# A change to a kernel

A Trainium2 kernel in raw Bass. Each change is traced through the code before it is run; then its result is given, and at the end why.

## The inputs

From the reference program:

~~~python
kernel_name = 'mk_decoder_preln_d1_seqx_r8_14d6cb'
~~~

The reference program's inputs, by name, type and shape:

~~~text
x: float32 [8, 128, 256]
ctx_2048: float32 [8, 128, 256]
L0_attn_W_dq: float32 [256, 128]
L0_attn_W_uq: float32 [128, 224]
L0_attn_W_qr: float32 [128, 32]
L0_attn_W_dkv: float32 [256, 170]
L0_attn_W_ukv: float32 [170, 480]
L0_attn_W_kr: float32 [256, 32]
L0_attn_W_o: float32 [256, 256]
L0_attn_q_ln_w: float32 [128]
L0_attn_q_ln_b: float32 [128]
L0_attn_kv_ln_w: float32 [170]
L0_attn_kv_ln_b: float32 [170]
L0_xattn_Wh: float32 [2, 128, 128]
L0_xattn_wg_w: float32 [256, 256]
L0_xattn_wo_w: float32 [256, 256]
L0_xattn_gn_gamma: float32 [256]
L0_xattn_gn_beta: float32 [256]
L0_ffn_gate_w: float32 [16, 256]
L0_ffn_w_gate_up: float32 [16, 256, 352]
L0_ffn_w_down: float32 [16, 176, 256]
L0_ffn_shared_gate_up: float32 [256, 704]
L0_ffn_shared_down: float32 [352, 256]
~~~

## The kernel

This version passes the check below. Parts that the changes do not touch are left out, as marked.

~~~python
import numpy as np
import concourse.bass as bass
from concourse import mybir
from contextlib import ExitStack
T = 128
B = 8
D = 256
KD = D // 128
H, DH = 16, 16
HN = 14
NOPE = HN * DH
ROPE = (H - HN) * DH
QP = D // 2
KP = 2 * D // 3
KPH = KP // 2
MW = QP + KP + 2 * ROPE
QW = D + ROPE
CH = 4
NC = H // CH
# ... lines 20 to 22 left out
I = 176
# ... lines 24 to 28 left out
LN_EPS, GN_EPS = 1e-5, 1e-3
# ... lines 30 to 35 left out
C_ID, C_ROPE, C_HEAD, C_DECAY = 0, 128, 128 + 4 * DH, 128 + 4 * DH + 8
# ... lines 37 to 73 left out
def decoder_layer(nc, x, x_t, ctx_in, table, table_b, table_r, w_m, w_q, w_kv, w_out, ln_q, ln_kv, wh, wh_t, wg, wo, gn,
# ... lines 75 to 78 left out
    with ctx:
        def sb(name, shape, dt=f32):
            return ctx.enter_context(nc.sbuf_tensor(name, shape, dt))
        def sem(name):
            return ctx.enter_context(nc.semaphore(name))
        ffn_in = nc.dram_tensor("ffn_in", [B * T, D], f32).ap()
        expert_out = nc.dram_tensor("expert_out", [DUMMY + BLOCKS * T, D], f32).ap()
        tab = sb("tab", [128, C_N])
        wm_s = sb("wm_s", [128, KD, MW])
        idf = tab[:, C_ID:C_ID + 128]
        tabr = wm_s[:].rearrange("p k n -> p (k n)")[:, 0:R_N]
# ... lines 90 to 96 stand in the diff
        lnq_s = sb("lnq_s", [128, 2])
        lnkv_s = sb("lnkv_s", [KPH, 2, 2])
        wh_s = sb("wh_s", [128, XH, HD])
        wg_s = sb("wg_s", [128, KD, D])
        wo_s = sb("wo_s", [128, KD, D])
        gn_s = sb("gn_s", [128, KD, 2])
        gate_s = sb("gate_s", [128, KD, 32])
        gu_s = sb("gu_s", [128, KD, E, 2 * I])
        dn_s = sb("dn_s", [IH, 2, E, D])
        sgu_s = sb("sgu_s", [128, KD, 2 * SI])
        x_s = sb("x_s", [128, B, D])
# ... lines 108 to 115 left out
        lat = sb("lat", [128, 2, QP + KP])
        cqT = sb("cqT", [128, 2, T])
        ckvT = sb("ckvT", [KPH, 2, 2, T])
        qk = sb("qk", [128, 2, 2 * D])
# ... lines 120 to 124 left out
        prT = sb("prT", [128, PR, CH, T])
        rden = sb("rden", [128, 2, H])
        den = sb("den", [128, 2, H])
        oT = sb("oT", [128, 2, KD, T])
        xb = sb("xb", [128, 2, D])
        bxT = sb("bxT", [128, 2, KD, T])
        cT = qx_s[:].rearrange("p b k t -> p (b k t)")[:, 0:B * D].rearrange("p (h b t) -> p h b t", h=XH, b=B)
        wht_s, whm_s = bxT[:, 0], bxT[:, 1]
        xTr = gu_s[:, 1, E // 2:, :].rearrange("p e n -> p (e n)")[:, 0:KD * B * T].rearrange(
            "p (k b t) -> p k b t", k=KD, b=B)
# ... lines 135 to 140 stand in the diff
        agp = sb("agp", [128, 2, 2, 2, 2])
# ... lines 142 to 149 stand in the diff
        NX = 3
        XPARTS = [(0, 1), (1, 2), (2, 8)]
        ld_x = [sem(f"ld_x{i}") for i in range(NX)]
        (ld_table, ld_table_b, ld_w_m, ld_w_q, ld_w_kv, ld_ln, ld_w_out, ld_ctx0, ld_ctx1, ld_wh, ld_wh_t,
         ld_wg_wo, ld_gate, ld_shared, ld_gate_up, ld_down) = [sem(n) for n in (
            "ld_table ld_table_b ld_w_m ld_w_q ld_w_kv ld_ln ld_w_out ld_ctx0 ld_ctx1 ld_wh ld_wh_t ld_wg_wo ld_gate "
            "ld_shared ld_gate_up ld_down").split()]
        ld_table_r, ld_identity, ld_x_t = sem("ld_table_r"), sem("ld_identity"), [sem(f"ld_x_t{i}") for i in range(2)]
        ld_decay = sem("ld_decay")
        pe_w_mean, dve_centred, dve_latents = sem("pe_w_mean"), sem("dve_centred"), sem("dve_latents")
        dve_block_hot, act_block_numbers, pool_block_numbers = sem("dve_block_hot"), sem("act_block_numbers"), sem("pool_block_numbers")
        set_ones, set_pool, set_mean = sem("set_ones"), sem("set_pool"), sem("set_mean")
        (pe_latents, pe_latents_T, pe_keys_values, pe_queries, pe_qk_T, pe_scores, pe_probs_T,
         pe_weighed, pe_rden_T, pe_attn_out, pe_x1_T, pe_cross_scores) = [sem(n) for n in (
            "pe_latents pe_latents_T pe_keys_values pe_queries pe_qk_T pe_scores pe_probs_T pe_weighed "
            "pe_rden_T pe_attn_out pe_x1_T pe_cross_scores").split()]
        pe_gates, dve_gates, act_last_gates = sem("pe_gates"), sem("dve_gates"), sem("act_last_gates")
        pe_wh_square, pe_ctx_keys, pe_ctx_values = sem("pe_wh_square"), sem("pe_ctx_keys"), sem("pe_ctx_values")
        chain = sem("chain")
        (dve_x_var, dve_queries, dve_qk_T, dve_row_max, dve_x1, dve_x1_var,
         dve_x1_normed, dve_latents_var, dve_latents_normed, dve_attn_normed, dve_rden) = [sem(n) for n in (
            "dve_x_var dve_queries dve_qk_T dve_row_max dve_x1 dve_x1_var dve_x1_normed "
            "dve_latents_var dve_latents_normed dve_attn_normed dve_rden").split()]
        (act_exp, act_keys_values, act_rden_T, act_probs_T, act_x1_T,
# ... lines 174 to 181 stand in the diff
            "dve_decayed pe_mix dve_mix_var pool_mix_rstd dve_mix_normed pe_mix_T act_mix_T pool_gated "
            "pe_cross_out dve_x2_var pool_x2_rstd dve_ffn_in pe_ffn_in_T act_ffn_in_T pe_logits").split()]
        pe_logits_T, act_logits_T = sem("pe_logits_T"), sem("act_logits_T")
        dve_x2, pe_shared_up = sem("dve_x2"), sem("pe_shared_up")
        (dve_logits, act_router_exp, dve_top2, pe_counts, dve_block_experts) = [sem(n) for n in (
            "dve_logits act_router_exp dve_top2 pe_counts dve_block_experts").split()]
        dve_slot_hot, pe_slot_table, dve_rows, dma_ffn_in = [sem(n) for n in "dve_slot_hot pe_slot_table dve_rows dma_ffn_in".split()]
        act_shared_silu, dve_shared_hidden, pe_shared_down, dve_shared_added = [sem(n) for n in (
            "act_shared_silu dve_shared_hidden pe_shared_down dve_shared_added").split()]
        dma_gathered = [sem(f"dma_gathered{i}") for i in range(RB)]
        dma_scattered = [sem(f"dma_scattered{i}") for i in range(RB)]
        (pe_block_T, dve_block_T, pe_expert_up, act_expert_silu, dve_hidden, pe_hidden_T, act_hidden_T,
         pe_expert_down, act_expert_out) = [sem(n) for n in (
            "pe_block_T dve_block_T pe_expert_up act_expert_silu dve_hidden pe_hidden_T act_hidden_T "
            "pe_expert_down act_expert_out").split()]
        dma_token_outputs = [sem(f"dma_token_outputs{i}") for i in range(B)]
        dve_ring = sem("dve_ring")
        dve_first_sum, dve_second_sum, dma_out = sem("dve_first_sum"), sem("dve_second_sum"), sem("dma_out")
# ... lines 200 to 202 left out
            return flat[:, at:at + cols]
        prr = [pr_s[:].rearrange("p r h t -> p (r h t)"), 0]
        ptr = [prT[:].rearrange("p r h t -> p (r h t)"), 0]
        qtr = [qkT[:].rearrange("p r h t -> p (r h t)"), 0]
        qkr = [qk[:].rearrange("p r t -> p (r t)"), 0]
        aT, atmp = sb("aT", [128, XH, T])[:], sb("atmp", [128, XH, T])[:]
        yh = [xh, xb]
        yT = [xT, bxT]
        zT = [oT, prr[0][:, 0:KD * 2 * T].rearrange("p (k b t) -> p k b t", k=KD, b=2)]
        mix_bank = [0, 6, 7, 1]
# ... lines 213 to 219 stand in the diff
        ffn_bank = lambda q: bank[4 if q < PAIRS - 1 else 2]
        xfT = ck_s
        lgx = carve(qtr, B * E + B)
        lg, second_gap = lgx[:, 0:B * E].rearrange("p (t e) -> p t e", t=B), lgx[:, B * E:]
        exx = carve(qtr, B * E + B)
        ex, second_exp = exx[:, 0:B * E].rearrange("p (t e) -> p t e", t=B), exx[:, B * E:]
        rest = carve(qtr, B * E).rearrange("p (t e) -> p t e", t=B)
        s8 = sb("s8", [128, 8, B])
        oh = carve(qtr, 2 * B * E).rearrange("p (k t e) -> p k t e", k=2, t=B)
        lgT = carve(qtr, 2 * B * E)
# ... lines 230 to 263 left out
        def xpart(b):
            return [i for i, (lo, hi) in enumerate(XPARTS) if lo <= b < hi][0]
        block = ctx.enter_context(nc.Block())
        @block.sync
        def _(sp):
            xv = x.rearrange("b p d -> p b d")
            sp.dma_start(wm_s[:], w_m.rearrange("(k p) n -> p k n", p=128)).then_inc(ld_w_m, 16)
            sp.dma_start(x_s[:, 0:1, :], xv[:, 0:1, :]).then_inc(ld_x[0], 16)
# ... lines 272 to 274 left out
            sp.dma_start(x_s[:, 1:2, :], xv[:, 1:2, :]).then_inc(ld_x[1], 16)
# ... lines 276 to 278 left out
            sp.dma_start(x_s[:, 2:8, :], xv[:, 2:8, :]).then_inc(ld_x[2], 16)
# ... lines 280 to 313 left out
            for t in range(B - 2):
                sp.wait_ge(dve_second_sum, t + 1)
                sp.dma_start(out[t, :, :], x_s[:, t, :]).then_inc(dma_out, 16)
            sp.wait_ge(dve_shared_added, PAIRS)
            sp.dma_start(out[B - 2, :, :], x_s[:, B - 2, :]).then_inc(dma_out, 16)
            for r in range(RB):
                sp.wait_ge(dma_scattered[r], 16 * len(range(r, BLOCKS, RB)))
            sp.wait_ge(dma_out, 16 * B)
        @block.gpsimd
        def _(pool):
            nc.gpsimd.memset(halfpow[:], -0.5).then_inc(set_pool, 1)
            nc.gpsimd.memset(v_s[:], 0.0).then_inc(set_pool, 1)
            pool.wait_ge(set_pool, 2)
            def rsqrt(kind, b, ready, done):
                pool.wait_ge(ready, b + 1)
                nc.gpsimd.tensor_tensor(rs[:, kind, b % 2, :], ve[:, kind, b % 2, :], halfpow[:, 0:1],
# ... lines 330 to 336 stand in the diff
                    pool.wait_ge(pe_rden_T, b)
# ... lines 338 to 345 stand in the diff
                if tiles(i + 2):
                    rsqrt_latent(i + 2)
                if tiles(i - 1):
                    rsqrt(LX1, i - 1, dve_x1_var, pool_x1_rstd)
            spread_rden(B - 1)
            rsqrt(LX1, B - 1, dve_x1_var, pool_x1_rstd)
            def rsqrt_pair(kind, q, ready, done):
                pool.wait_ge(ready, q + 1)
                nc.gpsimd.tensor_tensor(rsp[:, kind, q % 2, :], vep[:, kind, q % 2, :], halfpow[:, 0:2], ALU.pow).then_inc(done, 1)
            def gate_mix(q):
# ... lines 356 to 375 left out
            for k in range(2):
                last = nc.gpsimd.tensor_tensor(num_b[:, 0, k * B:(k + 1) * B, :], num[:, k * B:(k + 1) * B, :],
                                               tabr[:, R_TOK:R_TOK + B].unsqueeze(2).to_broadcast([128, B, BLOCKS]), ALU.mult)
# ... lines 379 to 394 left out
        def _(pe):
            mm, tr = nc.tensor.matmul, nc.tensor.transpose
            def front_project(b):
                pe.wait_ge(ld_x_t[0 if b < 2 else 1], 16)
                if b >= 2:
                    pe.wait_ge(dve_queries, b)
                for k in range(KD):
                    if b == 0:
                        pe.wait_ge(dve_centred, k + 1)
                    last = mm(latent_bank(b)[:, 0:MW], xTr[:, k, b, :], wm_s[:, k, :], start=k == 0, stop=k == KD - 1)
                last.then_inc(pe_latents, 1)
            def weight_mean():
                pe.wait_ge(set_mean, 1)
                pe.wait_ge(ld_w_m, 16)
                for k in range(KD):
                    last = mm(bank[2][:, 0:MW], mean_w[:], wm_s[:, k, :], start=k == 0, stop=k == KD - 1)
                last.then_inc(pe_w_mean, 1)
            def latent_transpose(b):
                pe.wait_ge(dve_latents_normed, b + 1)
                tr(latent_bank(b)[:, 0:T], lat[:, b % 2, 0:QP], idf)
                for k in range(2):
                    last = tr(latent_bank(b)[0:KPH, (k + 1) * T:(k + 2) * T],
# ... lines 417 to 435 stand in the diff
                pe.wait_ge(act_keys_values, b + 1)
                if b == 1:
                    pe.wait_ge(act_ctx_keys, 4)
                if b == 2:
                    pe.wait_ge(act_ctx_values, 4)
                for k in range(4):
                    last = tr(qk_bank(b)[:, k * T:(k + 1) * T], qk[:, b % 2, k * 128:(k + 1) * 128], idf)
                last.then_inc(pe_qk_T, 1)
# ... lines 444 to 449 stand in the diff
                pe.wait_ge(dve_qk_T, b + 1)
                for g in range(2):
                    for r in range(NC):
                        rows = slice(32 * r, 32 * r + 32)
                        last = mm(score_bank(r)[:, g * 2 * T:(g + 1) * 2 * T].rearrange("p (h k) -> p h k", h=2),
                                  qkT[rows, b % 2, g, :], kbd[rows, b % 2, g, :, :], start=False, stop=g == 1,
                                  skip_group_check=True)
                last.then_inc(pe_scores, 1)
            def prob_transpose(n):
# ... lines 459 to 461 left out
                for h in range(CH):
                    last = tr(bank[2][:, h * T:(h + 1) * T], pr_s[:, n % 2, h, :], idf)
                last.then_inc(pe_probs_T, 1)
            def weigh_values(n):
                b, c = n // NC, n % NC
# ... lines 467 to 470 left out
                for h in range(CH):
                    v0 = (4 * half + h) * 2 * DH
                    v0 = VB - DH + v0 if par else v0
                    last = mm(bank[6][2 * DH * h:2 * DH * (h + 1), half * T:(half + 1) * T],
                              v_s[:, b % 3].rearrange("p a n -> p (a n)")[:, v0:v0 + 2 * DH], prT[:, n % PR, h, :],
                              start=c == 0, stop=c == NC - 1, skip_group_check=True)
# ... lines 477 to 479 left out
            def rden_transpose(b):
                pe.wait_ge(pool_rden_spread, b + 1)
                for k in range(KD):
                    last = mm(bank[6][:, (KD + k) * T:(KD + k + 1) * T], rdx[:, k * T:(k + 1) * T], idf,
                              start=False, stop=False, is_transpose=True, skip_group_check=True)
                last.then_inc(pe_rden_T, 1)
            def out_project(b):
                pe.wait_ge(dve_attn_normed, b + 1)
                pe.wait_ge(dve_qk_T, min(b + 3, B))
                if b == B - 2:
                    pe.wait_ge(act_x1_T, b)
                if b == B - 1:
                    pe.wait_ge(act_exp, NC * B - 2)
                for k in range(KD):
                    last = mm(out_bank(b)[:, 0:D], oT[:, b % 2, k, :], wout_s[:, k, :], start=k == 0, stop=k == KD - 1)
# ... lines 495 to 508 stand in the diff
                if b == 0:
                    pe.wait_ge(act_exp, NC * B - 3)
                for h in range(XH):
                    last = mm(bank[7][:, h * T:(h + 1) * T], ck_s[:, h, b, :], qx_s[:, b, XH + h, :],
                              start=b == 0 and h == 0, stop=b == B - 1, skip_group_check=True)
                last.then_inc(pe_cross_scores, 1)
            def wh_square():
                pe.wait_ge(ld_wh_t, 16)
                for h in range(XH):
# ... lines 518 to 526 left out
            def ctx_values(g, j):
                if g == 0:
                    pe.wait_ge(ld_wh, 16)
                    pe.wait_ge(act_ctx_keys, j + 1)
                else:
                    pe.wait_ge(act_keys_values, 3) if j else pe.wait_ge(dve_qk_T, 2)
                for u in range(2):
                    for h in range(XH):
                        last = mm(ctx_value_bank(g, j)[:, u * D + h * HD:u * D + (h + 1) * HD],
                                  cT[:, h, 4 * g + 2 * j + u, :], wh_s[:, h, :], start=True, stop=True)
                last.then_inc(pe_ctx_values, 1)
            def gates(q, m):
                if m == 0:
                    pe.wait_ge(act_x1_T, 2 * q + 2)
# ... lines 541 to 546 left out
            tiles = lambda b: 0 <= b < B
            pe.wait_ge(set_mean, 1)
            for k in range(7):
                mm(bank[7][:, 0:T], mean_w[:], mean_w[:], start=True, stop=True)
            weight_mean()
            wh_square()
            front_project(0)
            front_project(1)
            ctx_keys(0, 0)
            pe.wait_ge(ld_identity, 16)
            latent_transpose(0)
# ... lines 558 to 598 stand in the diff
                if tiles(i - 1):
                    pe.wait_ge(act_rden_T, i)
                    weigh_values(n - 2)
                    weigh_values(n - 1)
                if i == B - 1:
                    gates(2, 0)
                    gates(2, 1)
                if tiles(i + 1):
                    qk_transpose(i + 1)
# ... lines 608 to 631 stand in the diff
            rden_transpose(B - 1)
            cross_transpose(B - 2)
            cross_scores(0)
            cross_scores(1)
            out_project(B - 1)
            for b in range(2, B - 1):
                cross_scores(b)
            cross_transpose(B - 1)
            cross_scores(B - 1)
            gates(3, 0)
# ... lines 642 to 648 left out
            def mix_transpose(q):
# ... lines 650 to 652 left out
                for b in range(2):
                    for k in range(KD):
                        last = tr(bank[2][:, (2 * k + b) * T:(2 * k + b + 1) * T],
                                  yh[q % 2][:, b, k * 128:(k + 1) * 128], idf)
# ... lines 657 to 666 left out
            def ffn_transpose(q):
# ... lines 668 to 670 left out
                elif q:
                    pe.wait_ge(act_ffn_in_T, q)
                for b in range(2):
                    for k in range(KD):
                        last = tr(ffn_bank(q)[:, (2 * k + b) * T:(2 * k + b + 1) * T],
                                  x1_s[:, 2 * q + b, k * 128:(k + 1) * 128], idf)
# ... lines 677 to 685 left out
            def logits_transpose():
                pe.wait_ge(act_logits_T, 1)
                for b in range(2):
                    last = tr(bank[5][:, (2 + b) * T:(3 + b) * T], lgT[:, b * T:(b + 1) * T], idf)
                last.then_inc(pe_logits, 1)
            def shared_up(q, c, halves=(0, 1)):
# ... lines 692 to 695 left out
                elif q:
# ... lines 697 to 714 left out
            def count_pairs():
# ... lines 716 to 718 left out
                for t in range(B - 1):
                    mm(rank[:, (t + 1) * E:].rearrange("p (t e) -> p t e", e=E), onesb[:],
                       mb[:, t:t + 1, :].to_broadcast([128, B - 1 - t, E]), start=t == 0, stop=False,
# ... lines 722 to 736 left out
            def block_transpose(i):
# ... lines 738 to 741 left out
                for k in range(KD):
                    last = tr(bank[6 + i % 2][:, k * T:(k + 1) * T], bx[:, slot, k * 128:(k + 1) * 128], idf)
                last.then_inc(pe_block_T, 1)
            def hidden_transpose(i):
# ... lines 746 to 750 left out
                for k in range(2):
                    last = tr(hidden_bank(i)[0:IH, k * T:(k + 1) * T], bh[:, i % 2, k * IH:(k + 1) * IH], idf)
# ... lines 753 to 851 left out
        def _(act):
            copy = lambda o, i: nc.scalar.activation(o, i, ACT.Copy)
            def exps(n):
                act.wait_ge(dve_row_max, n + 1)
                if n >= 2:
                    act.wait_ge(pe_probs_T, n - 1)
                if n >= 2 * NC and n % NC == 0:
                    act.wait_ge(dve_rden, n // NC - 1)
                for h in range(CH):
                    d0 = n % NC // 2 * 8 + 2 * h + n % 2
                    last = nc.scalar.activation(pr_s[:, n % 2, h, :], score_bank(n)[:, h * T:(h + 1) * T], ACT.Exp,
                                                bias=mx[:, n % 4, h:h + 1], accum_out=den[:, n // NC % 2, d0:d0 + 1])
                last.then_inc(act_exp, 1)
            def kv_out(b):
                act.wait_ge(pe_keys_values, b + 1)
                if b >= 2:
                    act.wait_ge(pe_qk_T, b - 1)
                if b >= 3:
                    act.wait_ge(pe_weighed, NC * (b - 2))
                copy(qk[:, b % 2, D:D + NOPE], bank[3][:, 0:NOPE])
                copy(v_s[:, b % 3, :, 0:VB - DH].rearrange("p a (h e) -> p a h e", h=8)[:, :, :, 0:DH],
                     bank[3][:, NOPE:NOPE + D].rearrange("p (a h d) -> p a h d", a=2, h=8)).then_inc(act_keys_values, 1)
            def rdT_out(b):
                act.wait_ge(pe_rden_T, b + 1)
                if b >= 1:
                    act.wait_ge(dve_attn_normed, b)
                copy(rdT, bank[6][:, KD * T:2 * KD * T]).then_inc(act_rden_T, 1)
            def prT_out(n):
                act.wait_ge(pe_probs_T, n + 1)
                if n >= PR:
                    act.wait_ge(pe_weighed, n - PR + 1)
                copy(prT[:, n % PR, :, :].rearrange("p k t -> p (k t)"), bank[2][:]).then_inc(act_probs_T, 1)
# ... lines 884 to 890 stand in the diff
                                     ACT.Relu).then_inc(act_last_gates, 1)
            def latents_out(b):
                act.wait_ge(pe_latents_T, b + 1)
                nc.scalar.activation(cqT[:, b % 2, :], latent_bank(b)[:, 0:T], ACT.Identity, scale=lnq_s[:, 0:1], bias=lnq_s[:, 1:2])
                for k in range(2):
                    last = nc.scalar.activation(ckvT[:, b % 2, k, :], latent_bank(b)[0:KPH, (k + 1) * T:(k + 2) * T],
                                                ACT.Identity, scale=lnkv_s[:, k, 0:1], bias=lnkv_s[:, k, 1:2])
                last.then_inc(act_latents, 1)
            def wh_square_out():
                act.wait_ge(pe_wh_square, 1)
# ... lines 901 to 908 left out
            tiles = lambda b: 0 <= b < B
# ... lines 910 to 913 left out
            act.dma_start(lnkv_s[:], ln_kv.rearrange("(k p) n -> p k n", p=KPH)).then_inc(ld_ln, 16)
            act.dma_start(wq_s[:], w_q).then_inc(ld_w_q, 16)
            wh_square_out()
            ctx_keys_out(0, 0)
            act.wait_ge(ld_ln, 32)
            latents_out(0)
            ctx_keys_out(0, 1)
            kv_out(0)
            latents_out(1)
            ctx_values_out(0, 0)
# ... lines 924 to 950 stand in the diff
            prT_out(NC * B - 1)
            rdT_out(B - 1)
            x1T_out(B - 2)
            x1T_out(B - 1)
            def yT_out(q):
                act.wait_ge(pe_mix_T, q + 1)
                if q >= 2:
                    act.wait_ge(pool_gated, q - 1)
                for k in range(KD):
                    last = nc.scalar.activation(yT[q % 2][:, k, :, :].rearrange("p b t -> p (b t)"),
# ... lines 961 to 1030 left out
            act.dma_start(out[B - 1, :, :], x_s[:, B - 1, :]).then_inc(dma_out, 16)
        @block.vector
        def _(dve):
            V = nc.vector
            count = [0]
            def link(ins):
                count[0] += 1
                ins.then_inc(chain, 1)
                dve.wait_ge(chain, count[0])
            def variance(kind, b, src, eps, done):
                link(V.bn_stats(st[:, 0, :], src))
                link(V.bn_aggr(ag[:, kind, b % 2, :], st[:, 0, :]))
                V.tensor_scalar_add(ve[:, kind, b % 2, :], ag[:, kind, b % 2, 1:2], eps).then_inc(done, 1)
            def normalize(kind, b, o, src):
                return V.tensor_scalar(o, src, ag[:, kind, b % 2, 0:1], rs[:, kind, b % 2, :], ALU.subtract, ALU.mult)
            def x_variance(b):
# ... lines 1047 to 1053 stand in the diff
                    dve.wait_ge(act_exp, n - 3)
                V.tensor_reduce(mx[:, n % 4, :], score_bank(n)[:].rearrange("p (h k) -> p h k", h=CH), op=ALU.max,
                                axis=AX.X, negate=True).then_inc(dve_row_max, 1)
            def qk_out(b):
                dve.wait_ge(pe_qk_T, b + 1)
                if b >= 2:
                    dve.wait_ge(pe_scores, b - 1)
                V.tensor_copy(qkT[:, b % 2, 0:2, :], qk_bank(b)[:, 0:2 * T].rearrange("p (g t) -> p g t", g=2))
                for g in range(2):
                    last = V.tensor_tensor(kbd[:, b % 2, g, :, :],
                                           qk_bank(b)[:, (2 + g) * T:(3 + g) * T].unsqueeze(1).to_broadcast([128, 2, T]),
                                           tab[:, C_HEAD:C_HEAD + 2].unsqueeze(2).to_broadcast([128, 2, T]), ALU.mult)
                last.then_inc(dve_qk_T, 1)
            def rope(which, src, dst, done, scale=None):
                t = rope_t[:, which, :]
                cs = tab[:, C_ROPE:C_ROPE + 2 * ROPE]
                if scale is None:
                    link(V.tensor_tensor(t, src, cs, ALU.mult))
                else:
                    link(V.scalar_tensor_tensor(t, src, scale, cs, ALU.mult, ALU.mult))
                V.tensor_tensor(dst, t[:, 0:ROPE], t[:, ROPE:2 * ROPE], ALU.add).then_inc(done, 1)
            def q_out(b):
                dve.wait_ge(pe_queries, b + 1)
                if b >= 2:
                    dve.wait_ge(pe_qk_T, b - 1)
                link(V.tensor_copy(qk[:, b % 2, 0:NOPE], latent_bank(b)[:, 0:NOPE]))
                rope(0, latent_bank(b)[:, NOPE:NOPE + 2 * ROPE], qk[:, b % 2, NOPE:D], dve_queries)
            def latent_variance(b):
                dve.wait_ge(pe_latents, b + 1)
                V.bn_stats(st[:, 0, :], latent_bank(b)[:, 0:QP])
# ... lines 1084 to 1091 stand in the diff
                    dve.wait_ge(pe_latents_T, b - 1)
                    dve.wait_ge(pe_qk_T, b - 1)
                dve.wait_ge(pool_latents_rstd, b + 1)
# ... lines 1095 to 1104 stand in the diff
                                           lnkv_s[:, k, 0:1], lnkv_s[:, k, 1:2], ALU.mult, ALU.add)
                last.then_inc(dve_latents, 1)
            def centre_weights():
                dve.wait_ge(pe_w_mean, 1)
                for k in range(KD):
                    V.tensor_tensor(wm_s[:, k, :], wm_s[:, k, :], bank[2][:, 0:MW], ALU.subtract).then_inc(dve_centred, 1)
            def denominators(b):
                dve.wait_ge(act_exp, NC * (b + 1))
                if b >= 2:
                    dve.wait_ge(pool_rden_spread, b - 1)
# ... lines 1115 to 1119 left out
            def out_normalize(b):
                dve.wait_ge(pe_weighed, NC * (b + 1))
# ... lines 1122 to 1125 left out
            def residual_attention(b):
                dve.wait_ge(pe_attn_out, b + 1)
                V.tensor_tensor(x1_s[:, b, :], bank[3 if b < B - 1 else 0][:, 0:D], x_s[:, b, :], ALU.add).then_inc(dve_x1, 1)
            def x1_variance(b):
                dve.wait_ge(dve_x1, b + 1)
                variance(LX1, b, x1_s[:, b, :], LN_EPS, dve_x1_var)
            def x1_normalize(b):
                dve.wait_ge(pool_x1_rstd, b + 1)
                if b >= 2:
                    dve.wait_ge(pe_x1_T, b - 1)
                normalize(LX1, b, xb[:, b % 2, :], x1_s[:, b, :]).then_inc(dve_x1_normed, 1)
            V.memset(onesb[:], 1.0).then_inc(set_ones, 1)
            V.memset(mean_w[:], 1.0 / D).then_inc(set_mean, 1)
            x_variance(0)
            centre_weights()
            latent_variance(0)
            dve.wait_ge(ld_table, 16)
            latent_normalize(0)
            x_variance(1)
            latent_variance(1)
# ... lines 1146 to 1159 stand in the diff
                if tiles(i + 2):
                    latent_variance(i + 2)
                if i >= B - 2:
                    gates_out(i - (B - 2))
                if tiles(i - 1):
                    out_normalize(i - 1)
                if i == B - 1:
                    gates_out(2)
                if tiles(i + 1):
                    qk_out(i + 1)
                if tiles(i + 2):
# ... lines 1171 to 1183 stand in the diff
            x1_variance(B - 1)
            x1_normalize(B - 1)
            dve.wait_ge(pe_cross_scores, B)
            dve.wait_ge(ld_decay, 16)
            link(V.tensor_tensor(atmp, bank[7][:, 0:XH * T].rearrange("p (h t) -> p h t", h=XH),
                                 tab[:, C_DECAY:C_DECAY + XH * T].rearrange("p (h t) -> p h t", h=XH), ALU.mult))
            link(V.scalar_tensor_tensor(aT, atmp, -1.0, atmp, ALU.mult, ALU.max))
            V.tensor_scalar_max(aT, aT, 1.0).then_inc(dve_decayed, 1)
            def variance_pair(kind, q, src, eps, done):
                V.bn_stats(st[:, 0, :], src[:, 0, :])
                link(V.bn_stats(st[:, 1, :], src[:, 1, :]))
                V.bn_aggr(agp[:, kind, q % 2, 0, :], st[:, 0, :])
                link(V.bn_aggr(agp[:, kind, q % 2, 1, :], st[:, 1, :]))
# ... lines 1197 to 1213 left out
            def ffn_variance(q):
                dve.wait_ge(pe_cross_out, q + 1)
                V.tensor_tensor(x_s[:, 2 * q:2 * q + 2, :].rearrange("p b d -> p (b d)"), bank[cross_bank[q % 2]][:],
# ... lines 1217 to 1220 left out
                variance_pair(FFN, q, x_s[:, 2 * q:2 * q + 2, :], LN_EPS, dve_x2_var)
            def ffn_normalize(q):
                dve.wait_ge(pool_x2_rstd, q + 1)
                normalize_pair(FFN, q, x1_s[:, 2 * q:2 * q + 2, :], x_s[:, 2 * q:2 * q + 2, :]).then_inc(dve_ffn_in, 1)
# ... lines 1225 to 1231 left out
            def shared_add(q):
                dve.wait_ge(pe_shared_down, q + 1)
                pair = x_s[:, 2 * q:2 * q + 2, :].rearrange("p b d -> p (b d)")
# ... lines 1235 to 1251 left out
            iota = tab[:, C_IOTA:C_IOTA + E].unsqueeze(1).to_broadcast([128, B, E])
            wide = lambda s: s.unsqueeze(2).to_broadcast([128, B, E])
# ... lines 1254 to 1281 left out
            link(V.tensor_tensor(c, bank[2][:, B * E:(B + 1) * E].unsqueeze(2).to_broadcast([128, E, B]),
                                 tabr[:, R_THR:R_THR + B].unsqueeze(1).to_broadcast([128, E, B]), ALU.is_gt))
            link(V.reduce_sum(nb[:, 0, :], c, AX.X))
            link(V.tensor_tensor(cmp, nb[:, 0, :].unsqueeze(1).to_broadcast([128, E, E]),
# ... lines 1286 to 1289 left out
            link(V.tensor_tensor(t128[:, 0], bank[2][:, 0:B * E].rearrange("p (t e) -> p t e", e=E),
                                 nb[:, 2, :].unsqueeze(1).to_broadcast([128, B, E]), ALU.add))
            link(V.tensor_tensor(ohp, t128[:, 0:1].to_broadcast([128, 2, B, E]), oh, ALU.mult))
# ... lines 1293 to 1297 left out
            V.tensor_tensor(num, tabr[:, R_BLK:R_BLK + BLOCKS].unsqueeze(1).to_broadcast([128, 2 * B, BLOCKS]),
                                 posf[:, 2, :].unsqueeze(2).to_broadcast([128, 2 * B, BLOCKS]), ALU.is_equal).then_inc(dve_block_hot, 1)
            V.tensor_tensor(hot, tabr[:, R_SLOT:R_SLOT + T].unsqueeze(1).to_broadcast([128, 2 * B, T]),
                            posf[:, 1, :].unsqueeze(2).to_broadcast([128, 2 * B, T]), ALU.is_equal).then_inc(dve_slot_hot, 1)
# ... lines 1302 to 1317 left out
            link(V.tensor_tensor(bcmp, nb[0:1, 1, :].unsqueeze(1).to_broadcast([1, BLOCKS, E]),
                                 tabr[0:1, R_BLK:R_BLK + BLOCKS].unsqueeze(2).to_broadcast([1, BLOCKS, E]), ALU.is_le))
# ... lines 1320 to 1336 left out
            def weigh_pair(t):
                dve.wait_ge(dve_shared_added, min(t // 2 + 1, PAIRS - 1))
                for k in range(2):
                    for u in (t, t + 1):
                        dve.wait_ge(dve_first_sum, u + 1) if k else dve.wait_ge(dma_token_outputs[u], 16)
                        V.scalar_tensor_tensor(x_s[:, u, :], yg[u][:, k, :], top_w[k][:, u:u + 1], x_s[:, u, :],
# ... lines 1343 to 1363 left out
            for b in range(2):
# ... lines 1365 to 1367 left out
                V.tensor_tensor(x_s[:, t, :], last_pair_out(b), x_s[:, t, :], ALU.add).then_inc(dve_shared_added, 1)
def kernel(**inputs):
# ... lines 1370 to 1380 left out
    arrays = {
# ... lines 1382 to 1389 left out
        "w_kv": _np.concatenate([g[a + "W_ukv"][:, :NOPE],
                                 by_quadrant(g[a + "W_ukv"][:, NOPE:]).transpose(0, 3, 2, 1, 4, 5).reshape(KP, D)], 1),
# ... lines 1392 to 1415 left out
~~~

## The check

Each version is built for the chip and then run in the instruction-level simulator with its race detector on. The run must end, and the outputs must be finite and agree with the reference within bounds. A version can fail by a data race, a semaphore race, a deadlock, NaN or inf, wrong values, a read of memory that it has not written, or a refusal by the build. The simulator fills memory that was never written with NaN and refuses most reads of bytes that still belong to an earlier tile.

## Change 1, to the kernel above

~~~diff
--- before.py
+++ after.py
@@ -90,7 +90,7 @@
         tabb = sb("tabb", [128, 3 * 128], bf16)
         maskb, trib, idb = (tabb[:, i * 128:(i + 1) * 128] for i in range(3))
         onesb = sb("onesb", [128, 128], bf16)
-        halfpow = sb("halfpow", [128, 3])
+        halfpow = sb("halfpow", [128, B])
         wq_s = sb("wq_s", [128, QW])
         wkv_s = sb("wkv_s", [KPH, 2, NOPE + D])
         wout_s = sb("wout_s", [128, KD, D])
@@ -135,6 +135,7 @@
         rdx = bxT[:, 1].rearrange("p k t -> p (k t)")
         rdT = bxT[:, 0].rearrange("p k t -> p (k t)")
         st = sb("st", [128, 2, 6])
+        stx, agx = sb("stx", [128, B, 6]), sb("agx", [128, B, 2])
         ag = sb("ag", [128, 2, 2, 2])
         ve = sb("ve", [128, 2, 2, 1])
         rs = sb("rs", [128, 2, 2, 1])
@@ -142,8 +143,10 @@
         vep = sb("vep", [128, 2, 2, 2])
         rsp = sb("rsp", [128, 2, 2, 2])
         ag2 = sb("ag2", [128, 2, 2, 2])
-        ve2 = sb("ve2", [128, 2, 3])
-        rs2 = sb("rs2", [128, 2, 3])
+        vex = sb("vex", [128, B])
+        rsx = sb("rsx", [128, B])
+        ve2 = sb("ve2", [128, 2, 2])
+        rs2 = sb("rs2", [128, 2, 2])
         LX, LX1 = range(2)
         MIX, FFN = range(2)
         bank = [ctx.enter_context(nc.psum_tensor(f"bank{i}", [128, 512], f32)) for i in range(8)]
@@ -174,8 +177,8 @@
          act_latents, act_wh_square, act_ctx_keys, act_ctx_values) = [sem(n) for n in (
             "act_exp act_keys_values act_rden_T act_probs_T act_x1_T "
             "act_latents act_wh_square act_ctx_keys act_ctx_values").split()]
-        (pool_latents_rstd, pool_x1_rstd, pool_rden_spread) = [sem(n) for n in (
-            "pool_latents_rstd pool_x1_rstd pool_rden_spread").split()]
+        (pool_latents_rstd, pool_x_rstd, pool_x1_rstd, pool_rden_spread) = [sem(n) for n in (
+            "pool_latents_rstd pool_x_rstd pool_x1_rstd pool_rden_spread").split()]
         (dve_decayed, pe_mix, dve_mix_var, pool_mix_rstd, dve_mix_normed, pe_mix_T, act_mix_T,
          pool_gated, pe_cross_out, dve_x2_var, pool_x2_rstd, dve_ffn_in, pe_ffn_in_T, act_ffn_in_T,
          pe_logits) = [sem(n) for n in (
@@ -213,7 +216,7 @@
         latent_bank = lambda b: bank[6 if b == 1 else 4]
         score_bank = lambda n: bank[(7, 0, 1, 5)[n % NC]]
         qk_bank = lambda b: bank[3 if b else 5]
-        x1T_bank = lambda b: bank[4 if b < B - 4 else 3 if b < B - 1 else 0]
+        x1T_out_bank = lambda b: bank[3][:, D:2 * D] if b < B - 1 else bank[0][:, 0:D]
         ctx_key_bank = lambda g, h: bank[(6, 3)[h] if g else h]
         ctx_value_bank = lambda g, j: bank[3 if g else j]
         cross_bank = [3, 0]
@@ -330,7 +333,10 @@
                                         ALU.pow).then_inc(done, 1)
             def rsqrt_latent(b):
                 pool.wait_ge(dve_latents_var, b + 1)
-                nc.gpsimd.tensor_tensor(rs2[:, b % 2, :], ve2[:, b % 2, :], halfpow[:], ALU.pow).then_inc(pool_latents_rstd, 1)
+                nc.gpsimd.tensor_tensor(rs2[:, b % 2, :], ve2[:, b % 2, :], halfpow[:, 0:2], ALU.pow).then_inc(pool_latents_rstd, 1)
+            def rsqrt_x(n, lo, hi):
+                pool.wait_ge(dve_x_var, n)
+                nc.gpsimd.tensor_tensor(rsx[:, lo:hi], vex[:, lo:hi], halfpow[:, lo:hi], ALU.pow).then_inc(pool_x_rstd, 1)
             def spread_rden(b):
                 pool.wait_ge(dve_rden, b + 1)
                 if b >= 1:
@@ -338,8 +344,11 @@
                 nc.gpsimd.tensor_copy(rdx.rearrange("p (h d) -> p h d", h=H),
                                       rden[:, b % 2, :].unsqueeze(2).to_broadcast([128, H, DH])).then_inc(pool_rden_spread, 1)
             tiles = lambda b: 0 <= b < B
+            rsqrt_x(1, 0, 1)
             rsqrt_latent(0)
+            rsqrt_x(2, 1, 2)
             rsqrt_latent(1)
+            rsqrt_x(3, 2, B)
             for i in range(B):
                 if tiles(i - 1):
                     spread_rden(i - 1)
@@ -417,19 +426,19 @@
                               lat[:, b % 2, QP + k * KPH:QP + (k + 1) * KPH], idf)
                 last.then_inc(pe_latents_T, 1)
             def keys_values(b):
-                pe.wait_ge(act_latents, b + 1) if b < 2 else pe.wait_ge(dve_latents, b - 1)
                 if b == 1:
                     pe.wait_ge(act_keys_values, 1)
                 if b == 2:
                     pe.wait_ge(act_ctx_values, 3)
                 if b >= 3:
                     pe.wait_ge(dve_x1, b - 2)
+                if b >= 4:
+                    pe.wait_ge(act_x1_T, b - 3)
                 for k in range(2):
                     last = mm(bank[3][:, 0:NOPE + D], ckvT[:, b % 2, k, :], wkv_s[:, k, :], start=k == 0, stop=k == 1)
                 last.then_inc(pe_keys_values, 1)
             def queries(b):
-                if b >= 4:
-                    pe.wait_ge(act_x1_T, b - 3)
+                pe.wait_ge(act_latents, b + 1) if b < 2 else pe.wait_ge(dve_latents, b - 1)
                 mm(latent_bank(b)[:, 0:QW], cqT[:, b % 2, :], wq_s[:], start=True, stop=True).then_inc(pe_queries, 1)
             def qk_transpose(b):
                 pe.wait_ge(dve_queries, b + 1)
@@ -444,6 +453,8 @@
             def mask(b, r):
                 if b:
                     pe.wait_ge(act_exp, NC * (b - 1) + r + 1)
+                elif r == NC - 1:
+                    pe.wait_ge(dve_qk_T, 1)
                 mm(score_bank(r)[:].rearrange("p (h k) -> p h k", h=CH), idb, maskb.unsqueeze(1).to_broadcast([128, CH, T]),
                    start=True, stop=False, skip_group_check=True)
             def scores(b):
@@ -495,14 +506,11 @@
                 last.then_inc(pe_attn_out, 1)
             def cross_transpose(b):
                 pe.wait_ge(dve_x1_normed, b + 1)
-                if b < B - 4:
-                    pe.wait_ge(dve_latents, b + 3)
-                if b == B - 4:
-                    pe.wait_ge(dve_x1, b + 2)
-                if b == B - 3:
+                pe.wait_ge(dve_qk_T, min(b + 4, B))
+                if b >= B - 3:
                     pe.wait_ge(act_x1_T, b)
                 for k in range(KD):
-                    last = tr(x1T_bank(b)[:, k * T:(k + 1) * T], xb[:, b % 2, k * 128:(k + 1) * 128], idf)
+                    last = tr(x1T_out_bank(b)[:, k * T:(k + 1) * T], xb[:, b % 2, k * 128:(k + 1) * 128], idf)
                 last.then_inc(pe_x1_T, 1)
             def cross_scores(b):
                 pe.wait_ge(act_x1_T, b + 1)
@@ -558,41 +566,41 @@
             ctx_keys(0, 1)
             pe.wait_ge(ld_w_q, 16)
             pe.wait_ge(ld_w_kv, 16)
+            queries(0)
             keys_values(0)
-            queries(0)
             latent_transpose(1)
             ctx_values(0, 0)
             qk_transpose(0)
             ctx_values(0, 1)
-            keys_values(1)
-            queries(1)
             pe.wait_ge(ld_table_b, 16)
             mask(0, 0)
             pe.wait_ge(act_ctx_values, 2)
             mask(0, 1)
             mask(0, 2)
-            pe.wait_ge(dve_qk_T, 1)
             for i in range(B):
                 n = NC * i
                 mask(i, 3)
                 scores(i)
-                if i == B - 1:
-                    cross_transpose(i - 2)
+                if tiles(i + 1):
+                    queries(i + 1)
                 if tiles(i - 1):
                     prob_transpose(n - 1)
                     rden_transpose(i - 1)
+                if tiles(i + 1):
+                    keys_values(i + 1)
                 if i == B - 2:
                     pe.wait_ge(ld_wg_wo, 48)
                     gates(0, 0)
                     gates(0, 1)
+                if tiles(i + 2):
+                    front_project(i + 2)
                 if i == 0:
                     ctx_keys(1, 0)
                     ctx_keys(1, 1)
-                if tiles(i + 2):
-                    front_project(i + 2)
                 if i == 1:
                     ctx_values(1, 1)
                 if i == B - 1:
+                    cross_transpose(i - 2)
                     gates(1, 0)
                     gates(1, 1)
                 prob_transpose(n)
@@ -608,24 +616,21 @@
                     mask(i + 1, 0)
                     mask(i + 1, 1)
                 prob_transpose(n + 1)
+                if i == 0:
+                    ctx_values(1, 0)
                 if i == 1:
                     pe.wait_ge(ld_w_out, 16)
                 if tiles(i - 1):
                     out_project(i - 1)
+                if tiles(i - 2) and i < B - 1:
+                    cross_transpose(i - 2)
                 if tiles(i + 2):
                     latent_transpose(i + 2)
-                if i == 0:
-                    ctx_values(1, 0)
                 prob_transpose(n + 2)
                 weigh_values(n)
                 weigh_values(n + 1)
                 if tiles(i + 1):
                     mask(i + 1, 2)
-                if tiles(i - 2) and i < B - 1:
-                    cross_transpose(i - 2)
-                if tiles(i + 2):
-                    keys_values(i + 2)
-                    queries(i + 2)
             prob_transpose(NC * B - 1)
             weigh_values(NC * B - 2)
             weigh_values(NC * B - 1)
@@ -884,7 +889,7 @@
             def x1T_out(b):
                 act.wait_ge(pe_x1_T, b + 1)
                 copy(qx_s[:, b, XH:XH + KD, :].rearrange("p k t -> p (k t)"),
-                     x1T_bank(b)[:, 0:D]).then_inc(act_x1_T, 1)
+                     x1T_out_bank(b)).then_inc(act_x1_T, 1)
             def last_gates_out():
                 act.wait_ge(pe_gates, PAIRS)
                 nc.scalar.activation(qx_s[:, B - 2:B, 0:KD, :], bank[4][:].rearrange("p (k b t) -> p b k t", k=KD, b=2),
@@ -924,27 +929,27 @@
             ctx_values_out(0, 1)
             for i in range(B):
                 n = NC * i
-                if tiles(i + 1):
-                    kv_out(i + 1)
-                if i == B - 1:
-                    x1T_out(i - 2)
                 if tiles(i - 1):
                     prT_out(n - 1)
                 exps(n)
+                if tiles(i + 1):
+                    kv_out(i + 1)
                 if i == 0:
                     ctx_keys_out(1, 0)
                     ctx_keys_out(1, 1)
                 if i == 1:
                     ctx_values_out(1, 1)
+                if i == B - 1:
+                    x1T_out(i - 2)
                 if tiles(i - 1):
                     rdT_out(i - 1)
                 exps(n + 1)
                 prT_out(n)
                 exps(n + 2)
                 prT_out(n + 1)
-                exps(n + 3)
                 if i == 0:
                     ctx_values_out(1, 0)
+                exps(n + 3)
                 prT_out(n + 2)
                 if tiles(i - 2) and i < B - 1:
                     x1T_out(i - 2)
@@ -1047,7 +1052,16 @@
                 dve.wait_ge(ld_x[xpart(b)], 16)
                 link(V.bn_stats(st[:, 0, :], x_s[:, b, :]))
                 link(V.bn_aggr(ag[:, LX, b % 2, :], st[:, 0, :]))
-                V.tensor_scalar_add(ve2[:, b % 2, 2:3], ag[:, LX, b % 2, 1:2], LN_EPS).then_inc(dve_x_var, 1)
+                V.tensor_scalar_add(vex[:, b:b + 1], ag[:, LX, b % 2, 1:2], LN_EPS).then_inc(dve_x_var, 1)
+            def x_variances(lo, hi):
+                dve.wait_ge(ld_x[xpart(lo)], 16)
+                for b in range(lo, hi):
+                    last = V.bn_stats(stx[:, b, :], x_s[:, b, :])
+                link(last)
+                for b in range(lo, hi):
+                    last = V.bn_aggr(agx[:, b, :], stx[:, b, :])
+                link(last)
+                V.tensor_scalar_add(vex[:, lo:hi], agx[:, lo:hi, 1], LN_EPS).then_inc(dve_x_var, 1)
             def row_max(n):
                 dve.wait_ge(pe_scores, n // NC + 1)
                 if n >= 4:
@@ -1084,8 +1098,8 @@
                 link(V.bn_stats(st[:, 1, :], latent_bank(b)[:, QP:QP + KP]))
                 V.bn_aggr(ag2[:, b % 2, 0, :], st[:, 0, :])
                 link(V.bn_aggr(ag2[:, b % 2, 1, :], st[:, 1, :]))
-                dve.wait_ge(dve_x_var, b + 1)
-                V.scalar_tensor_tensor(ve2[:, b % 2, 0:2], ve2[:, b % 2, 2:3].to_broadcast([128, 2]), LN_EPS,
+                dve.wait_ge(dve_x_var, min(b + 1, 3))
+                V.scalar_tensor_tensor(ve2[:, b % 2, :], vex[:, b:b + 1].to_broadcast([128, 2]), LN_EPS,
                                        ag2[:, b % 2, :, 1], ALU.mult, ALU.add).then_inc(dve_latents_var, 1)
             def latent_normalize(b):
                 if b >= 2:
@@ -1095,10 +1109,11 @@
                 for j, (lo, hi) in enumerate(((0, QP), (QP, QP + KP))):
                     V.tensor_scalar(lat[:, b % 2, lo:hi], latent_bank(b)[:, lo:hi], ag2[:, b % 2, j, 0:1],
                                     rs2[:, b % 2, j:j + 1], ALU.subtract, ALU.mult)
-                rope(1, latent_bank(b)[:, QP + KP:MW], qk[:, b % 2, D + NOPE:2 * D], dve_latents_normed, rs2[:, b % 2, 2:3])
+                dve.wait_ge(pool_x_rstd, min(b + 1, 3))
+                rope(1, latent_bank(b)[:, QP + KP:MW], qk[:, b % 2, D + NOPE:2 * D], dve_latents_normed, rsx[:, b:b + 1])
             def latents_out(b):
                 dve.wait_ge(pe_latents_T, b + 1)
-                dve.wait_ge(pe_queries, b - 1)
+                dve.wait_ge(pe_keys_values, b - 1)
                 V.tensor_scalar(cqT[:, b % 2, :], latent_bank(b)[:, 0:T], lnq_s[:, 0:1], lnq_s[:, 1:2], ALU.mult, ALU.add)
                 for k in range(2):
                     last = V.tensor_scalar(ckvT[:, b % 2, k, :], latent_bank(b)[0:KPH, (k + 1) * T:(k + 2) * T],
@@ -1146,14 +1161,15 @@
             latent_normalize(1)
             q_out(0)
             qk_out(0)
-            x_variance(2)
+            x_variances(2, B)
             tiles = lambda b: 0 <= b < B
             for i in range(B):
                 if tiles(i - 1):
                     denominators(i - 1)
+                row_max(NC * i)
                 if tiles(i + 1):
                     q_out(i + 1)
-                for r in range(NC):
+                for r in range(1, NC):
                     row_max(NC * i + r)
                 if i == 0:
                     dve.wait_ge(ld_ln, 32)
@@ -1171,13 +1187,11 @@
                     latent_normalize(i + 2)
                 if tiles(i - 1):
                     residual_attention(i - 1)
+                    x1_variance(i - 1)
                 if tiles(i + 2):
                     latents_out(i + 2)
                 if tiles(i - 1):
-                    x1_variance(i - 1)
                     x1_normalize(i - 1)
-                if tiles(i + 3):
-                    x_variance(i + 3)
             denominators(B - 1)
             out_normalize(B - 1)
             residual_attention(B - 1)
~~~

### Trace

1. The hunks in order.
- `halfpow` grows from 3 to 8 columns.
- `stx`, `agx`, `vex` and `rsx` are new; `ve2` and `rs2` shrink to two columns.
- `pool_x_rstd` is a new semaphore.
- `x1T_bank` (bank 4, 3 or 0) becomes `x1T_out_bank`: bank 3 columns 256:512 for b<7, bank 0 columns 0:256 for b=7.
- Pool gets `rsqrt_x` three times.
- The latents wait moves from `keys_values` to `queries`, and the `act_x1_T` wait moves the other way.
- `mask` takes over the wait on `dve_qk_T` 1.
- `cross_transpose` gets new waits.
- The PE and ACT loops are reordered.
- DVE gets `x_variances(2, B)`, an earlier first `row_max`, `rsx` as rope scale, a wait on `pe_keys_values` in `latents_out`, and an earlier `x1_variance`.

2. Are the new statistics written before they are read? `memset(halfpow[:], -0.5)` covers all eight columns. `x_variance(0)` and `(1)` write `vex` 0 and 1; `x_variances(2, 8)` writes 2:8 after `ld_x[2]`. `dve_x_var` counts 1, 2, 3. Pool waits 1, 2, 3 and writes `rsx` 0:1, 1:2 and 2:8. The operands `vex[:, 2:8]` and `agx[:, 2:8, 1]` are both [128, 6]. `link(last)` waits for the last of six `bn_stats`; DVE is a strict FIFO, so the earlier five are behind that wait too. `latent_normalize(b)` waits `min(b + 1, 3)` before reading `rsx[:, b:b+1]`. This closes, and all SBUF operands are legal for Pool.

3. Can the Pool queue stall? `rsqrt_x(3, 2, B)` needs `x_variances`, which DVE reaches after `q_out(0)` and `qk_out(0)`. Those need `latent_normalize(1)`, served by `rsqrt_latent(1)`, which Pool issues earlier. No cycle.

4. `queries(b)` before `keys_values(b)`. `queries` waits for the latents, and `keys_values` follows it on PE, so `ckvT` is covered. In `latents_out(b)`, the wait `pe_keys_values >= b - 1` means keys_values(b-2) finished, and queries(b-2) precedes it in PE order. Both `cqT` and `ckvT` slots are free.

5. Trip i=0. `mask(0, 3)` waits `dve_qk_T` 1, which frees bank 5 from `qk_bank(0)`. `scores(0)`, then `queries(1)` into bank 6 after `act_latents` 2. DVE runs `row_max(0)`, then `q_out(1)`, giving `dve_queries` 2. `keys_values(1)` writes bank 3. `front_project(2)` waits `dve_queries` 2, so `ctx_keys(1, 0)` in bank 6 follows the read by `q_out(1)`. The internal waits of `ctx_keys` are left out. `qk_transpose(1)` waits `act_ctx_keys` 4; `ctx_values(1, 0)` waits `dve_qk_T` 2. ACT order is exps(0), kv_out(1), ctx_keys_out, exps 1 and 2, ctx_values_out(1, 0), exps(3). `row_max(3)` does not depend on the last, so it closes.

6. Trip i=1. `queries(2)` needs `dve_latents` 1, from DVE trip 0. ACT does prT_out(3), exps(4), kv_out(2); PE supplies scores(1), prob_transpose(3), then `keys_values(2)` after `act_ctx_values` 3. `ctx_values(1, 1)` waits `act_keys_values` 3. No cycle.

7. Middle and last trips for deadlock. At i=3, `keys_values(4)` waits `dve_x1` 2 and `act_x1_T` 1; both come from trip 2. At i=7, `cross_transpose(5)` waits `dve_qk_T` 8 and `act_x1_T` 5, both from trip 6. `x1T_out(5)` then releases `out_project(6)`, which waits `act_x1_T` 6. `cross_transpose(6)` needs `dve_x1_normed` 7, so residual 6 is finished. `cross_transpose(7)` in bank 0 is likewise behind residual 7. These close.

8. Bank 3 inside trips i=2..6. Does anything separate `residual_attention(i-1)` from `cross_transpose(i-2)`? PE now issues them adjacently:
`out_project(i - 1)`
`if tiles(i - 2) and i < B - 1: cross_transpose(i - 2)`
DVE's residual reads `bank[3 if b < B - 1 else 0][:, 0:D]` after `pe_attn_out >= i`. The transpose writes `bank[3][:, D:2 * D]`. Columns are disjoint, but bank and all four quadrants are the same.

9. Numbers for i=2. `out_project(1)` increments `pe_attn_out` to 2, and DVE may start reading bank 3. `cross_transpose(0)` waits `dve_x1_normed >= 1`, then `dve_qk_T >= min(4, 8) = 4`. The first is met by x1_normalize(0). The second comes from `qk_out(3)`, and in DVE trip 2 that call stands before `residual_attention(1)`. `out_project(1)` already waited for the same value 4. The `act_x1_T` wait applies only from b=5. Nothing waits for `dve_x1` 2, which the residual raises.

10. The PE write can therefore run while DVE reads. At i=6, b=4 is the same: the removed line `if b == B - 4: pe.wait_ge(dve_x1, b + 2)` asked for `dve_x1` 6, exactly residual 5, and the new code has `dve_qk_T` 8 instead. The earlier trips used bank 4 and did not need it. The PSUM page of the Trainium skill states that a TensorE write and a VectorE access to one bank and quadrant collide even at disjoint columns, raising an error and returning wrong read data.

11. Is another order hidden in the chain? `latent_transpose(i+2)` and later PE work come after the write, so they cannot help. The ACT read `x1T_out(i-2)` waits only `pe_x1_T`, so it too can meet the DVE read of bank 3. Elsewhere the kernel keeps engines apart within a bank: `pe.wait_ge(act_rden_T, i)` stands before `weigh_values(n - 2)`, which writes other columns of bank 6 than ACT reads.

12. Other bank 3 edges. `keys_values(i+1)` waits `dve_x1` i-1 and `act_x1_T` i-2, covering the previous trip's readers. Bank 4 no longer holds x1 transposes, so `front_project` needs only `dve_queries`. The bank and waits of `gates` are left out.

13. Weighing. No byte is shared by the step 9 pair, so values survive if the checker looks only at bytes. By bank, the accesses are unordered in five trips, and the transpose follows out_project directly, while DVE has just been released. Statistics, counters and progress close. The forecast is a PSUM bank conflict on bank 3, first at i=2, between `cross_transpose(0)` and `residual_attention(1)`.

Verdict before the run: it fails with a data race (chance of passing: 30 in 100).

### Result

The version failed with a data race.

~~~text
PsumBankConflict: PSUM bank conflict (core 0): DVE READ(bank3) and the earlier PE WRITE(bank3) both use PSUM bank 3, partitions 0-31, and nothing orders them: the earlier instruction is PE instruction #201 and engine DVE is only synchronized with PE instructions through #199.
Prior Instruction I-820 :  PE Matmult out=[dt.float32@bank3_set+384:[[512, 128], [1, 128]]] in=[dt.float32@tab_set:[[472, 128], [1, 128]], dt.float32@xb_set+128:[[512, 128], [1, 128]]] start_tensor_calc=True stop_tensor_calc=True is_transpose=True tile_size=(128, 128) tile_position=(0, 0)  update:S[pe_x1_T]++1
Current Instruction I-3974 : DVE TensorTensor wait:S[pe_attn_out]>=2 out=[dt.float32@x1_s_set+256:[[2048, 128], [1, 256]]] in=[dt.float32@bank3_set:[[512, 128], [1, 256]], dt.float32@x_s_set+256:[[2048, 128], [1, 256]]] op=AluOpType.add  update:S[dve_x1]++1
~~~

## Trying a fix

Steps 8 to 10 found it: I-820 is the k=1 transpose of `cross_transpose(0)`, I-3974 is `residual_attention(1)`, released by `pe_attn_out` 2. The transpose needs `dve_x1` b + 2, but only for b up to 4: at b=5 `out_project(6)` comes later and would deadlock.

~~~diff
--- before.py
+++ after.py
@@ -508,4 +508,6 @@
                 pe.wait_ge(dve_x1_normed, b + 1)
                 pe.wait_ge(dve_qk_T, min(b + 4, B))
+                if b < B - 3:
+                    pe.wait_ge(dve_x1, b + 2)
                 if b >= B - 3:
                     pe.wait_ge(act_x1_T, b)
~~~

In trips 2 to 6 the transpose now follows the residual's read, and `x1T_out` follows the transpose, so all three uses of bank 3 are ordered. Progress holds: `out_project(i - 1)` precedes the new wait, and DVE reaches that residual before `latents_out(i + 2)`, which needs later PE work. The remaining risk is a second fault in the left-out waits of `gates` or `ctx_keys`, whose surroundings were reordered. Chance of passing: 83 in 100.

The patched version passed the check.

The run confirms that waiting for `dve_x1` b + 2 closes the bank conflict and that no further fault follows under the check; the patched version was not run on a chip. It cures the fault; of the change it takes back only the removal of the wait on `dve_x1` 6 at b=4. What it gives up is the overlap of transposes 0 to 4 with the residual's read. Up to b=4 the kept wait on `dve_qk_T` adds nothing, with or without the patch: `out_project(b + 1)`, just before it on PE, has already waited for the same count.

## Why change 1 failed

The PSUM page of the Trainium skill gives the deciding rule: two engines may not use one bank and quadrant at once, even at disjoint columns. Before the change, transposes 0 to 3 wrote bank 4, and transpose 4 wrote bank 3 only after `dve_x1` 6.

On a chip an overlap would be harmful. The page measures a collision error, with reads mostly returning wrong data. Whether the two overlap in a given execution is timing (not run).

The trace in hindsight. Steps 8 to 10 decided it and hold. The result settles step 13's doubt: for two engines in PSUM, the checker judges by bank and quadrant, not only by byte. Step 11's second pair, `x1T_out` against the residual, is not named by the message; the patched version orders it too, because the transpose that `x1T_out` waits for now follows `dve_x1`. Steps 5 and 12 touched left-out waits of `ctx_keys` and `gates` and said so.

To carry over. When a PSUM output moves into a bank and quadrant that another engine also uses, even at other columns, look for something that orders the two accesses. A write that must follow a read can wait for the read's own counter or for one raised by a later compute instruction in the reader's queue, as `dve_x1_normed` does for transposes 5 to 7. A counter the reader's engine raises earlier in its queue, such as `dve_qk_T` here, does not order the read.
